# Channel attention block with depthwise convolution, Fourier branch, gated projection and residual

A Trainium2 kernel in raw Bass, and a series of changes to it. Each change is traced through the code, then its result is given.

Five instruction streams handle a batch of images, with a `Fori` loop on each but GpSimd's and semaphores as the only order between them. The work of an image is a fixed list of units that PE, ACT and DVE all follow in order, and each unit that uses the PE takes the next of three PSUM slots in `pslot`, two banks each. PE raises `filled` when a unit's result is complete, and the engine that reads it raises that slot's `emptied`. Units named `A` reduce the next image's pixel chunks in the middle of the current image's transforms; the chunks arrive in two `xs` slots and are split into high and low parts in `fxh` and `fxl`. The units `P0` and `P1` form the final projection, which DVE adds to the residual in `xs` before SP stores it.

## The inputs

The reference program's inputs, by name, type and shape:

~~~text
x: float32 [16, 512, 64, 64]
L0_conv_reduce_w: float32 [256, 512]
L0_conv_reduce_b: float32 [256]
L0_conv_dw_w: float32 [256, 1, 3, 3]
L0_conv_dw_b: float32 [256]
L0_conv_bn_gamma: float32 [256]
L0_conv_bn_beta: float32 [256]
L0_conv_bn_mean: float32 [256]
L0_conv_bn_var: float32 [256]
L0_conv_gate_w1: float32 [32, 256]
L0_conv_gate_b1: float32 [32]
L0_conv_gate_w2: float32 [256, 32]
L0_conv_gate_b2: float32 [256]
L0_conv_temperature: float32 [8, 1, 1]
L0_conv_post_w: float32 [512, 512]
L0_conv_post_b: float32 [512]
~~~

## The kernel

This version passes the check below. Parts that the changes do not touch are left out, as marked.

~~~python
from contextlib import ExitStack
import numpy as np
import concourse.bass as bass
from concourse import mybir
F32 = mybir.dt.float32
F32R = mybir.dt.float32r
ALU = mybir.AluOpType
ACT = mybir.ActivationFunctionType
AX_X = mybir.AxisListType.X
P = 128
S = 64
CH = 512
NCH = S * S // CH
BN_EPS = 1e-5
NORM_EPS = 1e-12
TAPS = [0, 1, 2, 3, 5, 6, 7, 8]
CONV_ROWS = 16
NCONV = S // CONV_ROWS
CONV_OPS = len(TAPS) * 2
CONV_EARLY = 16
CONV_PER_POST = [4, 3]
TSLOTS = 4
PSLOTS = 3
# ... lines 24 to 50 left out
def conv_before(p):
    return min(CONV_EARLY + sum(CONV_PER_POST[n % 2] for n in range(p)), CONV_OPS * NCONV)
def unit_order(with_next):
    order = [("CS", 0), ("T1", 0), ("R1", 0)]
    next_chunk = 0
    def reduce_next():
        nonlocal next_chunk
        if with_next:
            order.append(("A", next_chunk))
        next_chunk += 1
# ... lines 61 to 68 left out
    for j in range(8 + 3):
        if j < 8:
            order.append(("T2", j))
        if 1 <= j < 9:
            order.append(("D2", j - 1))
        if 2 <= j < 10:
            order.append(("T3", j - 2))
        if 3 <= j:
            order.append(("D3", j - 3))
        if j in (0, 3, 6, 9):
            reduce_next()
    order += [("W", 0), ("T4", 0), ("T4", 1)]
    reduce_next()
    order += [("D4", 0)]
    for i in range(8):
        if 1 <= i < 7:
# ... lines 85 to 91 left out
def build(nc, x, reduce_wt, dw, channel, bias_out, gate_w1t, gate_b1, gate_w2t, post_wt, fourier, identity, out):
    B = x.shape[0]
    KT = x.shape[1] // P
    CT = reduce_wt.shape[2] // P
    HG = gate_w1t.shape[2]
    order, order_last = unit_order(True), unit_order(False)
    PRE = NCH
    PER = len(order)
# ... lines 100 to 110 left out
    with ExitStack() as ctx:
        def sb(name, shape, dt=F32):
            return ctx.enter_context(nc.sbuf_tensor(name, shape, dt))
        def psum(name, shape):
            return ctx.enter_context(nc.psum_tensor(name, shape, F32))
        def sem(name):
            return ctx.enter_context(nc.semaphore(name))
        padded = sb("padded", [P, CT, S + 2, S + 2])
        xr = sb("xr", [P, CT, S + 1, S])
        EW = (S // 2 + 1) * S + 2
        eh = sb("eh", [P, CT, EW], F32R)
        el = sb("el", [P, CT, EW], F32R)
        Y = sb("Y", [P, CT, S, S])
# ... lines 124 to 137 left out
        Z = sb("Z", [P, 8, 3, S])
# ... lines 139 to 175 left out
        pw_raw = tt[:, 1].rearrange("p (t n) -> p t n", t=CT)
        pslot = psum("pslot", [P, PSLOTS, 1024])
        pgram = psum("pgram", [P, 512])
        psmall = psum("psmall", [P, 512])
        consts_in = sem("consts_in")
        xs_full = [sem(f"xs_full{k}") for k in range(2)]
        stored = [sem(f"stored{k}") for k in range(2)]
        cleared = sem("cleared")
        prep_act = sem("prep_act")
        prep_dve = sem("prep_dve")
        filled = sem("filled")
        emptied = [sem(f"emptied{k}") for k in range(PSLOTS)]
        gate_mm = sem("gate_mm")
# ... lines 189 to 215 left out
        def position(u, b, last):
            return PRE + (place_last if last else place)[u] + PER * b
        def slot(u, last):
            return (PRE + (place_last if last else place)[u]) % PSLOTS
        def wait_filled(eng, u, b, last=False):
            eng.wait_ge(filled, position(u, b, last) + 1)
        def wait_emptied(eng, u, b, last=False):
            n = PRE + (place_last if last else place)[u]
            eng.wait_ge(emptied[n % PSLOTS], n // PSLOTS + 1 + (PER // PSLOTS) * b)
        block = ctx.enter_context(nc.Block())
        def conv_view(ct, j, tap):
            dy, dx = tap // 3, tap % 3
            r = CONV_ROWS * j + dy
            return padded[:, ct, r:r + CONV_ROWS, dx:dx + S]
        def conv_out(ct, j):
            return xr[:, ct, CONV_ROWS * j:CONV_ROWS * (j + 1), 0:S]
        SMALL_STEPS = {}
        SMALL_NAMES = ["tot", "tsq", "nmaxed", "rn", "rnt", "rdiag0", "rdiag", "edge0", "edge1", "gplus", "gate",
                       "scores", "nmax", "rsum", "attn"]
        SMALL_WEIGHTS = [1, 1, 1, 1, 1, 1, 1, 1, 1, 1, 1, 19, 1, 1, 8]
# ... lines 236 to 239 left out
        SMALL_PER = at
        def small_at(name, b):
            return SMALL_STEPS[name] + SMALL_PER * b
        E_PER = 2 * 3 * CT
        MIRRORED_PER = 5 * CT
        def mirrored_at(i):
            return MIRRORED_PER // CT * (i // 4) + (2, 3, 5)[i % 4]
        XS_PER = 3 * 64
        @block.sync
        def _(sp):
            for dst, src in ((wr_raw, reduce_wt), (dw_sb[:], dw), (cv[:], channel), (po_b[:], bias_out),
                             (g1_sb[:], gate_w1t), (g2_sb[:], gate_w2t), (gb1[:], gate_b1),
                             (pw1[:], post_wt[:, 0:CT]), (pw_raw, post_wt[:, CT:2 * CT]),
                             (dft[:], fourier), (ident[:], identity)):
                sp.dma_start(dst, src).then_inc(consts_in, 16)
            def pixels(t, b, start, n):
                return t[b].rearrange("(t p) h w -> p t (h w)", p=P)[:, :, start:start + n]
            def load_x(b, k):
                sp.dma_start(xs[:, k % 2], pixels(x, b, CH * k, CH)).then_inc(xs_full[k % 2], 16)
            HALF = CH // 2
            LOWER = S * S // 2
            def load_res(b, k):
                for a in range(2):
                    sp.dma_start(xs[:, k % 2, :, HALF * a:HALF * (a + 1)],
                                 pixels(x, b, HALF * k + LOWER * a, HALF)).then_inc(xs_full[k % 2], 16)
            for k in range(NCH):
                if k >= 2:
                    sp.wait_ge(x_low, k - 1)
                load_x(0, k)
            def batch(b, last, more):
                if not last:
                    for k in range(2, NCH):
                        sp.wait_ge(x_low, k - 1 + NCH * (b + 1))
                        load_x(b + 1, k)
                    for k in range(2):
                        sp.wait_ge(x_low, NCH - 1 + k + NCH * (b + 1))
                        load_res(b, k)
                for k in range(NCH):
                    wait_emptied(sp, ("P1", k), b, last)
                    for a in range(2):
                        sp.dma_start(pixels(out, b, HALF * k + LOWER * a, HALF),
                                     xs[:, k % 2, :, HALF * a:HALF * (a + 1)]).then_inc(stored[k % 2], 16)
                    if k >= 1 and k + 1 < NCH:
                        sp.wait_ge(stored[(k - 1) % 2], 32 * ((k - 1) // 2 + 1) + 32 * (NCH // 2) * b)
                        load_res(b, k + 1)
                for k in range(2):
                    sp.wait_ge(stored[k], 32 * (NCH // 2) + 32 * (NCH // 2) * b)
                    if more:
                        load_x(b + 2, k)
            for k in range(2):
                sp.wait_ge(x_low, NCH - 1 + k)
                load_x(1, k)
            with sp.Fori(0, B - 2) as b:
                batch(b, False, True)
            batch(B - 2, False, False)
            for k in range(2):
                load_res(B - 1, k)
            batch(B - 1, True, False)
        @block.gpsimd
        def _(pool):
            nc.gpsimd.memset(padded[:, :, 0:S + 2:S + 1, :], 0.0).then_inc(cleared, 1)
            nc.gpsimd.memset(padded[:, :, 1:S + 1, 0:S + 2:S + 1], 0.0).then_inc(cleared, 1)
            nc.gpsimd.memset(attn[:], 0.0).then_inc(cleared, 1)
            nc.gpsimd.memset(ones[:], 1.0).then_inc(cleared, 1)
        @block.tensor
        def _(pe):
            pe.wait_ge(consts_in, 16 * 11)
            pe.wait_ge(cleared, 4)
            def split_product(dst, w, v, first=True, last=True):
                for n, (a, c) in enumerate(((0, 0), (0, 1), (1, 0))):
                    mm = nc.tensor.matmul(dst, w[a], v[c], start=first and n == 0, stop=last and n == 2,
                                          skip_group_check=True)
                return mm
            def reduce_chunk(k, slot_k, x_count):
                pe.wait_ge(x_low, x_count)
                for m in range(CT):
                    for t in range(KT):
                        cols = slice(P * m, P * (m + 1))
                        mm = split_product(pslot[:, slot_k, CH * m:CH * (m + 1)], (wrh[:, t, cols], wrl[:, t, cols]),
                                           (fxh[:, t, :], fxl[:, t, :]), t == 0, t == KT - 1)
                mm.then_inc(filled, 1)
            pe.wait_ge(prep_act, 3)
            pe.wait_ge(prep_dve, 6)
            for k in range(NCH):
                if k >= PSLOTS:
                    pe.wait_ge(emptied[k % PSLOTS], k // PSLOTS)
                reduce_chunk(k, k % PSLOTS, k + 1)
            def rows_of(image, ct, row, n):
                return image[:, ct].rearrange("p h w -> p (h w)")[:, S * row:S * (row + n)]
            def batch(b, last):
                pl = place_last if last else place
                def begin(u, *sources):
                    n = PRE + pl[u]
                    need = {n % PSLOTS: n // PSLOTS}
                    for v in sources:
                        m = PRE + pl[v]
                        need[m % PSLOTS] = max(need.get(m % PSLOTS, 0), m // PSLOTS + 1)
                    for k in sorted(need):
                        pe.wait_ge(emptied[k], need[k] + (PER // PSLOTS) * b)
                    return n % PSLOTS
                def transposes(u, part, tiles=8, sources=()):
                    k = begin(u, *sources)
                    for n in range(tiles):
                        t = nc.tensor.transpose(pslot[:, k, P * n:P * (n + 1)], part(n), ident[:])
                    t.then_inc(filled, 1)
# ... lines 345 to 358 left out
                for u in (order_last if last else order):
# ... lines 360 to 382 left out
                        def gram(mm):
                            if q < 3:
                                pe.wait_ge(mirrored, mirrored_at(i) + MIRRORED_PER * b)
                                ta, tb = transposed[("T1", i)] % TSLOTS, transposed[("R1", i)] % TSLOTS
                                rows = slice(0, P if q < 2 else S)
                                for n in range(8 if q < 2 else 1):
                                    mm = nc.tensor.matmul(pgram[:, P * ct:P * (ct + 1)], tt[rows, ta, P * n:P * (n + 1)],
                                                          tt[rows, tb, P * n:P * (n + 1)], start=(i == 0 and n == 0),
                                                          stop=(q == 2), skip_group_check=True)
                            return mm
                        transform(u, ("T1", i), lambda n: D1, gram)
                    elif kind == "T2":
                        transposes(u, lambda n: rows_of(Y, ct, 16 * q + 2 * n, 2), sources=[("D1", 4 * ct + 3)])
                        if i == 1:
                            pe.wait_ge(hid_ready, b + 1)
                            for t in range(CT):
                                mm = nc.tensor.matmul(psmall[:, 1 + t:2 + t], g2_sb[:, P * t:P * (t + 1)], hid[:],
                                                      start=True, stop=True)
                            mm.then_inc(gate_mm, 1)
                    elif kind == "D2":
                        transform(u, ("T2", i), lambda n: D2S if q == 0 and n == 0 else D2)
                    elif kind == "T3":
                        if q == 0:
                            pe.wait_ge(z_re, ct + 1 + CT * b)
                        pe.wait_ge(z_done, i + 1 + 8 * b)
                        transposes(u, lambda n: Z[:, n, 1:3].rearrange("p r k -> p (r k)"))
                    elif kind == "D3":
                        transform(u, ("T3", i), lambda n: D3S if q == 0 and n == 0 else D3)
                    elif kind == "W":
                        pe.wait_ge(small, small_at("attn", b))
                        k = begin(u)
                        for t in range(CT):
                            mm = nc.tensor.matmul(pslot[:, k, 512 * t:512 * t + KT * P], attn[:, t, :],
                                                  pw1[:, t, :], start=True, stop=True)
                        mm.then_inc(filled, 1)
                    elif kind == "T4":
                        transposes(u, lambda n: Y[:, n // 4].rearrange("p k h -> p (k h)")[:, 4 * i + n % 4::32],
# ... lines 420 to 422 left out
                    else:
                        half = int(kind[1])
                        if i == 0 and half == 0:
                            wait_emptied(pe, ("W", 0), b, last)
                            pe.wait_ge(edge_ready, b + 1)
                            for o in range(KT):
                                for t in range(CT):
                                    for w in (wah, wal):
                                        mm = nc.tensor.matmul(psmall[:, 128 + 32 * o:160 + 32 * o],
                                                              w[:, t, P * o:P * (o + 1)].bitcast(F32), edge[:, t, :],
                                                              start=(t == 0 and w is wah), stop=(t == 1 and w is wal))
                            mm.then_inc(edge_mm, 1)
                            pe.wait_ge(e_low, 3 * CT * (b + 1))
                        k = begin(u, ("D4", i), ("W", 0))
                        for m in range(2):
                            o = 2 * half + m
                            dst = pslot[:, k, CH * m:CH * (m + 1)]
                            cols = slice(P * o, P * (o + 1))
                            for t in range(CT):
                                split_product(dst, (pwh[:, t, cols], pwl[:, t, cols]),
                                              (fxh[:, CT * (i % 2) + t, :], fxl[:, CT * (i % 2) + t, :]),
                                              first=(t == 0), last=False)
                            for t in range(CT):
                                w = (wah[:, t, cols], wal[:, t, cols])
                                split_product(dst[:, 0:CH // 2], w, [part[:, t, 4 * S * i:4 * S * (i + 1)] for part in (eh, el)],
                                              first=False, last=(t == CT - 1))
                                top = S * (S // 2 - 4 * i) + S
                                v = [part[:, t, top:top - CH // 2:-1] for part in (eh, el)]
                                mm = split_product(dst[:, CH // 2:CH], w, v, first=False, last=(t == CT - 1))
                        mm.then_inc(filled, 1)
            with pe.Fori(0, B - 1) as b:
                batch(b, False)
            batch(B - 1, True)
        @block.scalar
        def _(act):
            act.wait_ge(consts_in, 16 * 11)
            act.wait_ge(prep_dve, 1)
            nc.scalar.activation(t_b[:], t_a[:], ACT.Sqrt).then_inc(prep_act, 1)
            nc.scalar.activation(wrh[:], wr_raw, ACT.Copy).then_inc(prep_act, 1)
            nc.scalar.activation(pwh[:], pw_raw, ACT.Copy).then_inc(prep_act, 1)
            act.wait_ge(cleared, 4)
            def split_high(k, full_count, count):
                if count:
                    act.wait_ge(filled, count)
                act.wait_ge(xs_full[k % 2], full_count)
                nc.scalar.activation(fxh[:], xs[:, k % 2], ACT.Copy).then_inc(x_high, 1)
            def pad_chunk(k, slot_k):
                for m in range(CT):
                    a = nc.scalar.activation(
                        padded[:, m, 1 + 8 * k:9 + 8 * k, 1:S + 1],
                        pslot[:, slot_k, CH * m:CH * (m + 1)].rearrange("p (h w) -> p h w", w=S),
                        ACT.Identity, bias=cv[:, REDUCE_B, m:m + 1])
                a.then_inc(emptied[slot_k], 1)
            def centre(j):
                for t in range(CT):
                    nc.scalar.activation(conv_out(t, j), conv_view(t, j, 4), ACT.Copy,
                                         scale=dw_sb[:, t, 4:5]).then_inc(centred, 1)
            def relu(j, base):
                act.wait_ge(tapped, CONV_OPS * (j + 1) + base)
                for t in range(CT):
                    nc.scalar.activation(conv_out(t, j), conv_out(t, j), ACT.Relu, scale=bn_s[:, t:t + 1],
                                         bias=bn_b[:, t:t + 1], accum_out=sums[:, t, j:j + 1]).then_inc(relu_done, 1)
            def squares(j, base):
                act.wait_ge(relu_done, CT * (j + 1) + base)
                for t in range(CT):
                    for half in range(2):
                        n = 2 * (CT * j + t) + half
                        if not (isinstance(base, int) and base + n == 0):
                            act.wait_ge(stats, n + 2 * base)
                        r = CONV_ROWS * j + 8 * half
                        nc.scalar.activation(pgram[:].rearrange("p (h w) -> p h w", w=S), xr[:, t, r:r + 8, :],
                                             ACT.Square, accum_out=ssq[:, t, 2 * j + half:2 * j + half + 1]).then_inc(stats, 1)
            for k in range(NCH):
                split_high(k, 16 * (k // 2 + 1), k)
                act.wait_ge(filled, k + 1)
                pad_chunk(k, k % PSLOTS)
                act.wait_ge(emptied[k % PSLOTS], k // PSLOTS + 1)
                if k % 2 == 1:
                    centre(k // 2)
            act.wait_ge(prep_dve, 4)
            for j in range(NCONV):
                relu(j, 0)
                squares(j, 0)
            def batch(b, last):
                wait = lambda u: wait_filled(act, u, b, last)
                done_taps = CONV_OPS * NCONV * (b + 1)
                done_relu = NCONV * CT * (b + 1)
                relu_at = [next(p for p in range(2 * NCH) if conv_before(p) >= CONV_OPS * (j + 1))
                           for j in range(NCONV)]
                def copy_tile(u):
                    k = slot(u, last)
                    nc.scalar.activation(tt[:, transposed[u] % TSLOTS, :], pslot[:, k, :],
                                         ACT.Copy).then_inc(emptied[k], 1)
                def split_next(k):
                    if not last and k < NCH:
                        position_before = position(("A", k - 1), b, last) + 1 if k else None
                        if k:
                            act.wait_ge(filled, position_before)
                        act.wait_ge(xs_full[k % 2], 64 + 16 * (k // 2 + 1) + XS_PER * b)
                        nc.scalar.activation(fxh[:], xs[:, k % 2], ACT.Copy).then_inc(x_high, 1)
                for u in (order_last if last else order):
                    kind, i = u
                    ct, q = i // 4, i % 4
                    if kind in ("CS", "T3", "R1"):
                        if kind == "R1":
                            at, n = (1024 * q, 1024) if q < 2 else (2048, S + 2)
                            blk = 3 * ct + q
                            act.wait_ge(e_sum, 2 * (blk + 1) + E_PER * b)
                            nc.scalar.activation(eh[:, ct, at:at + n], tt[:, transposed[u] % TSLOTS, 0:n],
                                                 ACT.Copy).then_inc(e_high, 1)
                        if kind == "CS":
                            split_next(0)
                            act.wait_ge(small, small_at("tsq", b))
                            nc.scalar.activation(nrm[:], tsq[:], ACT.Sqrt).then_inc(nrm_ready, 1)
                            act.wait_ge(gate_mm, 1 + 2 * b)
                            nc.scalar.activation(hid[:], psmall[0:HG, 0:1], ACT.Relu, bias=gb1[:],
                                                 scale=1.0 / (S * S)).then_inc(hid_ready, 1)
                        continue
                    if kind in ("P0", "P1"):
                        p = 2 * i + int(kind[1])
                        if p == 0:
                            act.wait_ge(edge_mm, b + 1)
                            nc.scalar.activation(z0[:].rearrange("p a b -> p (a b)"), psmall[:, 128:256],
                                                 ACT.Copy).then_inc(edge_out, 1)
                        for j in range(NCONV):
                            if not last and p == relu_at[j]:
                                relu(j, done_taps)
                                squares(j, done_relu)
                        continue
                    wait(u)
                    k = slot(u, last)
                    if kind in ("T1", "T2", "T4"):
                        copy_tile(u)
                    elif kind == "A":
                        pad_chunk(i, k)
                        split_next(i + 1)
                        if i in (3, 4, 6, 7):
                            wait_emptied(act, ("A", i), b)
                            if i == 3:
                                wait_emptied(act, ("A", 2), b)
                                centre(0)
                            elif i == 4:
                                centre(1)
                            elif i == 6:
                                wait_emptied(act, ("A", 5), b)
                                wait_emptied(act, ("A", 4), b)
                                centre(2)
                            else:
                                centre(3)
                    elif kind == "D1":
                        dst = Y[:, ct, :, 16 * q:16 * q + 16].rearrange("p k (n a) -> p k n a", a=2)
                        src = pslot[:, k, :].rearrange("p (n k a) -> p k n a", n=8, a=2)
                        nc.scalar.activation(dst, src, ACT.Copy).then_inc(emptied[k], 1)
                    elif kind == "D2":
                        v = pslot[:, k, :].rearrange("p (n r k) -> p n r k", n=8, r=2)
                        if i >= 1:
                            wait(("T3", i - 1))
                        nc.scalar.activation(Z[:, :, 0:2, :], v, ACT.Copy).then_inc(emptied[k], 1)
                        wait_emptied(act, u, b, last)
                        if q == 0:
                            nc.scalar.activation(packed[:], Z[:, 0, 0:2, 0:S:32], ACT.Square).then_inc(packed_sq, 1)
                            act.wait_ge(packed_sq, ct + 1 + CT * b)
                        act.wait_ge(z_im, i + 1 + 8 * b)
                        nc.scalar.activation(Z[:, :, 0:2, :], Z[:, :, 0:2, :], ACT.Square).then_inc(sq_ready, 1)
                        if i == 1:
                            act.wait_ge(gate_mm, 2 + 2 * b)
                            for t in range(CT):
                                a = nc.scalar.activation(gexp[:, t:t + 1], psmall[:, 1 + t:2 + t], ACT.Exp,
                                                         scale=-1.0, bias=ng_b2[:, t:t + 1])
                            a.then_inc(gexp_ready, 1)
                        if i == 3:
                            act.wait_ge(small, small_at("nmax", b))
                            for t in range(CT):
                                a = nc.scalar.activation(expd[:, t, :], scores[:, t, :], ACT.Exp,
                                                         bias=nmax[:, t:t + 1], accum_out=esum[:, t:t + 1])
                                a.then_inc(exp_ready, 1)
                    elif kind == "D3":
                        dst = Y[:, ct, 16 * q:16 * q + 16, :].rearrange("p k h -> p (k h)")
                        nc.scalar.activation(dst, pslot[:, k, :], ACT.Copy).then_inc(emptied[k], 1)
                    elif kind == "W":
                        nc.scalar.activation(wah[:].rearrange("p a b -> p (a b)"), pslot[:, k, :], ACT.Copy,
                                             scale=0.5).then_inc(w_high, 1)
                    elif kind == "D4":
                        if i == 0:
                            act.wait_ge(small, small_at("gate", b))
                        for t in range(CT):
                            a = nc.scalar.activation(
# ... lines 610 to 616 left out
        def _(dve):
            dve.wait_ge(consts_in, 16 * 11)
            nc.vector.tensor_scalar(t_a[:], cv[:, BN_VAR, :], BN_EPS, None, ALU.add).then_inc(prep_dve, 1)
            nc.vector.tensor_scalar(ng_b2[:], cv[:, GATE_B2, :], -1.0, None, ALU.mult)
            dve.wait_ge(prep_act, 1)
# ... lines 622 to 632 left out
            def split_low(k, count):
                dve.wait_ge(x_high, count)
                nc.vector.tensor_tensor(fxl[:], xs[:, k % 2], fxh[:].bitcast(F32), ALU.subtract).then_inc(x_low, 1)
            def conv_step(n, base, centre_base, chunks=None):
                j, tap, t = n // CONV_OPS, TAPS[n % CONV_OPS // CT], n % CT
                if n % CONV_OPS == 0:
                    dve.wait_ge(centred, CT * (j + 1) + centre_base)
                    if chunks is not None:
                        c = min(2 * j + 2, NCH - 1)
                        dve.wait_ge(emptied[c % PSLOTS], c // PSLOTS + 1)
                if n >= CT:
                    dve.wait_ge(tapped, n - CT + 1 + base)
                nc.vector.scalar_tensor_tensor(out=conv_out(t, j), in0=conv_view(t, j, tap),
                                               scalar=dw_sb[:, t, tap:tap + 1], in1=conv_out(t, j),
                                               op0=ALU.mult, op1=ALU.add).then_inc(tapped, 1)
            for k in range(NCH):
                if k:
# ... lines 650 to 653 left out
            def batch(b, last):
# ... lines 655 to 659 left out
                def step(ins, name=None, wait_for=True):
                    count[0] += 1
                    ins.then_inc(small, 1)
                    if name is not None:
                        assert SMALL_STEPS[name] == count[0], (name, count[0])
                    if wait_for:
                        dve.wait_ge(small, count[0] + SMALL_PER * b)
                def e_block(blk, b):
                    u = ("R1", blk // 3 * 4 + blk % 3)
                    before = made.index(u) - TSLOTS
                    if before >= 0:
                        v = made[before]
                        wait((used_by[v[0]], v[1]))
                    t, r = blk // 3, 16 * (blk % 3)
                    n = 16 if r < 32 else 2
                    dst = tt[:, transposed[u] % TSLOTS, 0:S * n].rearrange("p (h w) -> p h w", w=S)
                    top = S - r
                    nc.vector.tensor_tensor(dst[:, :, 1:S], xr[:, t, r:r + n, 1:S],
                                            xr[:, t, top:top - n:-1, S - 1:0:-1], ALU.add).then_inc(e_sum, 1)
                    nc.vector.tensor_tensor(dst[:, :, 0], xr[:, t, r:r + n, 0],
                                            xr[:, t, top:top - n:-1, 0], ALU.add).then_inc(e_sum, 1)
                def conv_early(n):
                    if last:
                        return
                    for _ in range(n):
                        if early[0] < CONV_EARLY:
                            conv_step(early[0], conv_base, centre_base)
                            early[0] += 1
                for u in (order_last if last else order):
                    kind, i = u
                    ct, q = i // 4, i % 4
                    k = slot(u, last)
                    if kind == "A":
                        if i + 1 < NCH:
                            wait(u)
                            split_low(i + 1, i + 2 + NCH * (b + 1))
                    elif kind == "CS":
                        if not last:
                            split_low(0, 1 + NCH * (b + 1))
                        dve.wait_ge(stats, 2 * NCONV * CT * (b + 1))
                        step(nc.vector.tensor_reduce(tot[:], sums[:], AX_X, ALU.add), "tot")
                        step(nc.vector.tensor_reduce(tsq[:], ssq[:], AX_X, ALU.add), "tsq")
                        dve.wait_ge(nrm_ready, b + 1)
                        step(nc.vector.tensor_scalar(nrm[:], nrm[:], NORM_EPS, None, ALU.max))
                        step(nc.vector.reciprocal(rn[:], nrm[:]), "rn")
# ... lines 705 to 711 left out
                        nc.vector.tensor_copy(cscale[:].rearrange("p a b -> p (a b)"),
                                              pslot[:, k, 0:CT * P]).then_inc(emptied[k], 1)
                    elif kind == "R1":
                        blk = 3 * ct + q
# ... lines 716 to 728 left out
                        dve.sem_inc(emptied[k], 1)
                        if q != 1:
                            nc.vector.tensor_scalar(tt[0:S, tb, 0:P], tt[0:S, tb, 0:P], 0.5, None,
                                                    ALU.mult).then_inc(mirrored, 1)
                        if blk + 1 < 3 * CT:
                            e_block(blk + 1, b)
                        if i == 6:
                            dve.wait_ge(e_low, 3 * CT * (b + 1))
                            step(nc.vector.tensor_tensor(edge[:], eh[:, :, 32 * S:0:-S].bitcast(F32),
                                                         el[:, :, 32 * S:0:-S].bitcast(F32), ALU.add), "edge0")
                            step(nc.vector.tensor_tensor(edge[:], edge[:], eh[:, :, 33 * S:S:-S].bitcast(F32),
                                                         ALU.subtract), "edge1")
                            nc.vector.tensor_tensor(edge[:], edge[:], el[:, :, 33 * S:S:-S].bitcast(F32),
                                                    ALU.subtract).then_inc(edge_ready, 1)
                    elif kind == "D2":
# ... lines 744 to 747 left out
                        dve.wait_ge(sq_ready, i + 1 + 8 * b)
                        nc.vector.tensor_tensor(Z[:, :, 1, :], Z[:, :, 0, :], Z[:, :, 1, :],
                                                ALU.subtract).then_inc(z_done, 1)
                        if q == 0:
                            dve.wait_ge(z_done, i + 1 + 8 * b)
                            nc.vector.tensor_copy(Z[:, 0, 1:3, 0:S:32], packed[:]).then_inc(z_re, 1)
                        if i == 2:
                            dve.wait_ge(gexp_ready, b + 1)
                            step(nc.vector.tensor_scalar(gplus[:], gexp[:], 1.0, None, ALU.add), "gplus")
                            step(nc.vector.reciprocal(gate[:], gplus[:]), "gate")
                            wait(("D1", 6))
                            wait_emptied(dve, ("CS", 0), b, last)
                            for t in range(CT):
                                for g in range(4):
                                    rows = slice(32 * g, 32 * g + 32)
                                    step(nc.vector.tensor_copy(gram_b[rows, t, :],
                                                               pgram[rows, P * t + 32 * g:P * t + 32 * g + 32]),
                                         wait_for=(t == CT - 1 and g == 3))
                            for t in range(CT):
                                step(nc.vector.transpose(gram_t[:, t, :], gram_b[:, t, :]), wait_for=(t == CT - 1))
                            step(nc.vector.tensor_tensor(gram_b[:], gram_b[:], gram_t[:], ALU.add))
                            for t in range(CT):
                                for g in range(4):
                                    rows = slice(32 * g, 32 * g + 32)
                                    step(nc.vector.scalar_tensor_tensor(
                                        out=scores[rows, t, :], in0=gram_b[rows, t, :],
                                        scalar=rnt[rows, t:t + 1], in1=cscale[rows, t, 32 * g:32 * g + 32],
                                        op0=ALU.mult, op1=ALU.mult), wait_for=(t == CT - 1 and g == 3))
                            step(nc.vector.tensor_reduce(nmax[:], scores[:], AX_X, ALU.max, negate=True), "nmax")
                        if i == 4:
                            dve.wait_ge(exp_ready, 2 * (b + 1))
                            step(nc.vector.reciprocal(rsum[:], esum[:]), "rsum")
                            for t in range(CT):
                                for g in range(4):
                                    rows = slice(32 * g, 32 * g + 32)
                                    step(nc.vector.tensor_scalar(attn[rows, t, 32 * g:32 * g + 32], expd[rows, t, :],
                                                                 rsum[rows, t:t + 1], None, ALU.mult), wait_for=False)
                    elif kind == "T3":
                        wait(u)
                        nc.vector.tensor_copy(tt[:, transposed[u] % TSLOTS, :], pslot[:, k, :]).then_inc(emptied[k], 1)
                        conv_early(2 if i == 7 else 1)
                    elif kind == "W":
# ... lines 790 to 794 left out
                    elif kind == "D4":
                        dve.wait_ge(f_high, i + 1 + NCH * b)
                        for t in range(CT):
                            low = nc.vector.scalar_tensor_tensor(
                                out=fxl[:, CT * (i % 2) + t, :], in0=pslot[:, k, CH * t:CH * (t + 1)],
                                scalar=gate[:, t:t + 1],
                                in1=fxh[:, CT * (i % 2) + t, :].bitcast(F32),
                                op0=ALU.mult, op1=ALU.subtract)
                        low.then_inc(emptied[k], 1)
                    elif kind in ("P0", "P1"):
                        half = int(kind[1])
                        if half == 0:
                            dve.wait_ge(xs_full[i % 2], (64 if last else 128) + 32 * (i // 2 + 1) + XS_PER * b)
                            if i == 0:
                                dve.wait_ge(edge_out, b + 1)
                            low = xs[:, i % 2, :, CH // 2:CH:S]
                            nc.vector.tensor_tensor(low, low, z0[:, :, 4 * i:4 * i + 4], ALU.add).then_inc(edge_added, 1)
                            dve.wait_ge(edge_added, i + 1 + NCH * b)
                        wait(u)
                        for m in range(2):
                            o = 2 * half + m
                            add = nc.vector.scalar_tensor_tensor(
                                out=xs[:, i % 2, o, :], in0=pslot[:, k, CH * m:CH * (m + 1)],
                                scalar=po_b[:, o:o + 1], in1=xs[:, i % 2, o, :],
                                op0=ALU.add, op1=ALU.add)
                        add.then_inc(emptied[k], 1)
                        if not last:
                            p = 2 * i + half
# ... lines 823 to 829 left out
_VECTORS = ["reduce_b", "dw_b", "bn_gamma", "bn_beta", "bn_mean", "bn_var", "gate_b2"]
def kernel(**inputs):
# ... lines 832 to 834 left out
    mid, cin = a["reduce_w"].shape
    def tiles(v):
        return v.reshape(-1, P).T
    def weight(w):
        return w.T.reshape(-1, P, w.shape[0]).transpose(1, 0, 2)
# ... lines 840 to 855 left out
    for name, v in layout.items():
        v = np.ascontiguousarray(v)
        arrays[f"in_{name}"] = v
        args[name] = nc.dram_tensor(f"in_{name}", v.shape, mybir.dt.from_np(v.dtype), kind="ExternalInput").ap()
    out = nc.dram_tensor("out_y", a["x"].shape, F32, kind="ExternalOutput").ap()
# ... lines 861 to 864 left out
~~~

## The check

Each version is built for the chip and then run in the instruction-level simulator with its race detector on. The run must end, and the outputs must be finite and agree with the reference within bounds. A version can fail by a data race (a PSUM bank conflict among them), a semaphore race, a deadlock, NaN or inf, wrong values, a read of memory that it has not written, or a refusal by the build. The simulator fills memory that was never written with NaN and refuses most reads of bytes that still belong to an earlier tile.

## Change 1, to the kernel above

This one passes the check and is taken as given; some later changes start from it.

~~~diff
--- before.py
+++ after.py
@@ -179,7 +179,8 @@
         psmall = psum("psmall", [P, 512])
         consts_in = sem("consts_in")
         xs_full = [sem(f"xs_full{k}") for k in range(2)]
-        stored = [sem(f"stored{k}") for k in range(2)]
+        res_full = [[sem(f"res_full{h}{k}") for k in range(2)] for h in range(2)]
+        stored = [[sem(f"stored{h}{k}") for k in range(2)] for h in range(2)]
         cleared = sem("cleared")
         prep_act = sem("prep_act")
         prep_dve = sem("prep_dve")
@@ -244,7 +245,8 @@
         MIRRORED_PER = 5 * CT
         def mirrored_at(i):
             return MIRRORED_PER // CT * (i // 4) + (2, 3, 5)[i % 4]
-        XS_PER = 3 * 64
+        XS_PER = 16 * (NCH // 2)
+        RES_PER = 32 * (NCH // 2)
         @block.sync
         def _(sp):
             for dst, src in ((wr_raw, reduce_wt), (dw_sb[:], dw), (cv[:], channel), (po_b[:], bias_out),
@@ -258,10 +260,13 @@
                 sp.dma_start(xs[:, k % 2], pixels(x, b, CH * k, CH)).then_inc(xs_full[k % 2], 16)
             HALF = CH // 2
             LOWER = S * S // 2
-            def load_res(b, k):
+            def rows(t, b, k, half, a):
+                return pixels(t, b, HALF * k + LOWER * a, HALF)[:, 2 * half:2 * half + 2]
+            def summed(k, half, a):
+                return xs[:, k % 2, 2 * half:2 * half + 2, HALF * a:HALF * (a + 1)]
+            def load_res(b, k, half):
                 for a in range(2):
-                    sp.dma_start(xs[:, k % 2, :, HALF * a:HALF * (a + 1)],
-                                 pixels(x, b, HALF * k + LOWER * a, HALF)).then_inc(xs_full[k % 2], 16)
+                    sp.dma_start(summed(k, half, a), rows(x, b, k, half, a)).then_inc(res_full[half][k % 2], 16)
             for k in range(NCH):
                 if k >= 2:
                     sp.wait_ge(x_low, k - 1)
@@ -273,17 +278,22 @@
                         load_x(b + 1, k)
                     for k in range(2):
                         sp.wait_ge(x_low, NCH - 1 + k + NCH * (b + 1))
-                        load_res(b, k)
+                        for half in range(2):
+                            load_res(b, k, half)
                 for k in range(NCH):
-                    wait_emptied(sp, ("P1", k), b, last)
-                    for a in range(2):
-                        sp.dma_start(pixels(out, b, HALF * k + LOWER * a, HALF),
-                                     xs[:, k % 2, :, HALF * a:HALF * (a + 1)]).then_inc(stored[k % 2], 16)
-                    if k >= 1 and k + 1 < NCH:
-                        sp.wait_ge(stored[(k - 1) % 2], 32 * ((k - 1) // 2 + 1) + 32 * (NCH // 2) * b)
-                        load_res(b, k + 1)
+                    for half in range(2):
+                        wait_emptied(sp, (f"P{half}", k), b, last)
+                        for a in range(2):
+                            sp.dma_start(rows(out, b, k, half, a),
+                                         summed(k, half, a)).then_inc(stored[half][k % 2], 16)
+                        n = 2 * k + half - 1
+                        if n >= 0 and n // 2 + 2 < NCH:
+                            kb, hb = n // 2, n % 2
+                            sp.wait_ge(stored[hb][kb % 2], 32 * (kb // 2 + 1) + RES_PER * b)
+                            load_res(b, kb + 2, hb)
                 for k in range(2):
-                    sp.wait_ge(stored[k], 32 * (NCH // 2) + 32 * (NCH // 2) * b)
+                    for half in range(2):
+                        sp.wait_ge(stored[half][k], RES_PER * (b + 1))
                     if more:
                         load_x(b + 2, k)
             for k in range(2):
@@ -293,7 +303,8 @@
                 batch(b, False, True)
             batch(B - 2, False, False)
             for k in range(2):
-                load_res(B - 1, k)
+                for half in range(2):
+                    load_res(B - 1, k, half)
             batch(B - 1, True, False)
         @block.gpsimd
         def _(pool):
@@ -518,7 +529,7 @@
                         position_before = position(("A", k - 1), b, last) + 1 if k else None
                         if k:
                             act.wait_ge(filled, position_before)
-                        act.wait_ge(xs_full[k % 2], 64 + 16 * (k // 2 + 1) + XS_PER * b)
+                        act.wait_ge(xs_full[k % 2], 16 * (k // 2 + 1) + XS_PER * (b + 1))
                         nc.scalar.activation(fxh[:], xs[:, k % 2], ACT.Copy).then_inc(x_high, 1)
                 for u in (order_last if last else order):
                     kind, i = u
@@ -694,8 +705,6 @@
                             wait(u)
                             split_low(i + 1, i + 2 + NCH * (b + 1))
                     elif kind == "CS":
-                        if not last:
-                            split_low(0, 1 + NCH * (b + 1))
                         dve.wait_ge(stats, 2 * NCONV * CT * (b + 1))
                         step(nc.vector.tensor_reduce(tot[:], sums[:], AX_X, ALU.add), "tot")
                         step(nc.vector.tensor_reduce(tsq[:], ssq[:], AX_X, ALU.add), "tsq")
@@ -732,6 +741,8 @@
                                                     ALU.mult).then_inc(mirrored, 1)
                         if blk + 1 < 3 * CT:
                             e_block(blk + 1, b)
+                        if i == 1 and not last:
+                            split_low(0, 1 + NCH * (b + 1))
                         if i == 6:
                             dve.wait_ge(e_low, 3 * CT * (b + 1))
                             step(nc.vector.tensor_tensor(edge[:], eh[:, :, 32 * S:0:-S].bitcast(F32),
@@ -803,13 +814,13 @@
                         low.then_inc(emptied[k], 1)
                     elif kind in ("P0", "P1"):
                         half = int(kind[1])
-                        if half == 0:
-                            dve.wait_ge(xs_full[i % 2], (64 if last else 128) + 32 * (i // 2 + 1) + XS_PER * b)
-                            if i == 0:
-                                dve.wait_ge(edge_out, b + 1)
-                            low = xs[:, i % 2, :, CH // 2:CH:S]
-                            nc.vector.tensor_tensor(low, low, z0[:, :, 4 * i:4 * i + 4], ALU.add).then_inc(edge_added, 1)
-                            dve.wait_ge(edge_added, i + 1 + NCH * b)
+                        dve.wait_ge(res_full[half][i % 2], 32 * (i // 2 + 1) + RES_PER * b)
+                        if i == 0 and half == 0:
+                            dve.wait_ge(edge_out, b + 1)
+                        tiles = slice(2 * half, 2 * half + 2)
+                        low = xs[:, i % 2, tiles, CH // 2:CH:S]
+                        nc.vector.tensor_tensor(low, low, z0[:, tiles, 4 * i:4 * i + 4], ALU.add).then_inc(edge_added, 1)
+                        dve.wait_ge(edge_added, 2 * i + half + 1 + 2 * NCH * b)
                         wait(u)
                         for m in range(2):
                             o = 2 * half + m
~~~

## Change 2, on top of change 1

~~~diff
--- before.py
+++ after.py
@@ -75,7 +75,7 @@
             order.append(("T3", j - 2))
         if 3 <= j:
             order.append(("D3", j - 3))
-        if j in (0, 3, 6, 9):
+        if j in (1, 3, 6, 8):
             reduce_next()
     order += [("W", 0), ("T4", 0), ("T4", 1)]
     reduce_next()
@@ -444,22 +444,23 @@
                                                               start=(t == 0 and w is wah), stop=(t == 1 and w is wal))
                             mm.then_inc(edge_mm, 1)
                             pe.wait_ge(e_low, 3 * CT * (b + 1))
-                        k = begin(u, ("D4", i), ("W", 0))
-                        for m in range(2):
-                            o = 2 * half + m
-                            dst = pslot[:, k, CH * m:CH * (m + 1)]
-                            cols = slice(P * o, P * (o + 1))
-                            for t in range(CT):
-                                split_product(dst, (pwh[:, t, cols], pwl[:, t, cols]),
-                                              (fxh[:, CT * (i % 2) + t, :], fxl[:, CT * (i % 2) + t, :]),
-                                              first=(t == 0), last=False)
+                        k = begin(u, ("W", 0))
+                        banks = [(pslot[:, k, CH * m:CH * (m + 1)], slice(P * (2 * half + m), P * (2 * half + m + 1)))
+                                 for m in range(2)]
+                        for dst, cols in banks:
                             for t in range(CT):
                                 w = (wah[:, t, cols], wal[:, t, cols])
                                 split_product(dst[:, 0:CH // 2], w, [part[:, t, 4 * S * i:4 * S * (i + 1)] for part in (eh, el)],
-                                              first=False, last=(t == CT - 1))
+                                              first=(t == 0), last=False)
                                 top = S * (S // 2 - 4 * i) + S
                                 v = [part[:, t, top:top - CH // 2:-1] for part in (eh, el)]
-                                mm = split_product(dst[:, CH // 2:CH], w, v, first=False, last=(t == CT - 1))
+                                split_product(dst[:, CH // 2:CH], w, v, first=(t == 0), last=False)
+                        wait_emptied(pe, ("D4", i), b, last)
+                        for dst, cols in banks:
+                            for t in range(CT):
+                                mm = split_product(dst, (pwh[:, t, cols], pwl[:, t, cols]),
+                                                   (fxh[:, CT * (i % 2) + t, :], fxl[:, CT * (i % 2) + t, :]),
+                                                   first=False, last=(t == CT - 1))
                         mm.then_inc(filled, 1)
             with pe.Fori(0, B - 1) as b:
                 batch(b, False)
@@ -541,8 +542,9 @@
                             act.wait_ge(e_sum, 2 * (blk + 1) + E_PER * b)
                             nc.scalar.activation(eh[:, ct, at:at + n], tt[:, transposed[u] % TSLOTS, 0:n],
                                                  ACT.Copy).then_inc(e_high, 1)
+                            if i == 1:
+                                split_next(0)
                         if kind == "CS":
-                            split_next(0)
                             act.wait_ge(small, small_at("tsq", b))
                             nc.scalar.activation(nrm[:], tsq[:], ACT.Sqrt).then_inc(nrm_ready, 1)
                             act.wait_ge(gate_mm, 1 + 2 * b)
@@ -555,6 +557,9 @@
                             act.wait_ge(edge_mm, b + 1)
                             nc.scalar.activation(z0[:].rearrange("p a b -> p (a b)"), psmall[:, 128:256],
                                                  ACT.Copy).then_inc(edge_out, 1)
+                            if not last:
+                                wait_emptied(act, ("A", 7), b)
+                                centre(3)
                         for j in range(NCONV):
                             if not last and p == relu_at[j]:
                                 relu(j, done_taps)
@@ -567,19 +572,17 @@
                     elif kind == "A":
                         pad_chunk(i, k)
                         split_next(i + 1)
-                        if i in (3, 4, 6, 7):
+                        if i in (3, 4, 6):
                             wait_emptied(act, ("A", i), b)
                             if i == 3:
                                 wait_emptied(act, ("A", 2), b)
                                 centre(0)
                             elif i == 4:
                                 centre(1)
-                            elif i == 6:
+                            else:
                                 wait_emptied(act, ("A", 5), b)
                                 wait_emptied(act, ("A", 4), b)
                                 centre(2)
-                            else:
-                                centre(3)
                     elif kind == "D1":
                         dst = Y[:, ct, :, 16 * q:16 * q + 16].rearrange("p k (n a) -> p k n a", a=2)
                         src = pslot[:, k, :].rearrange("p (n k a) -> p k n a", n=8, a=2)
~~~

The change shifts two reduce chunks in the order, issues the `wah`/`wal` products before the `pwh`/`pwl` ones, and moves `split_next(0)` and `centre(3)`. Two things are to be checked: whether the start flags on the two column halves of each `dst` bank preserve every partial sum already there, and whether `centre(3)` follows chunk 7's writes to `padded` and precedes the taps that wait on `centred`.

A slot of `pslot` has 1024 fp32 columns, so each `dst` of 512 columns is exactly one 2 KiB bank, and both column halves lie in it. `split_product` starts where `first` holds and `n == 0`. Per bank PE issues the lower half for `t == 0` with a start, the upper half for `t == 0` with a start, the lower half for `t == 1`, then the upper half for `t == 1`. By the Trainium skill's PSUM page, a start clears the written-bits of the whole bank on the quadrants written, and a matmul without a start overwrites where the bit is clear. The weights have 128 columns, so all four quadrants are hit. The upper half's start clears the bits of columns 0 to 255, and the lower half's first `t == 1` product overwrites the `t == 0` sum there.

`centre(3)` follows `wait_emptied(act, ("A", 7), b)`, and taps of `j == 3` wait for `centred` at `CT * 4` above its base, so that place holds. The `pwh` products then add to a lower half that lacks one channel tile's `wah`/`wal` term, so output rows 0 to 31 are wrong.

Verdict: it gives wrong values.

Result: the version gave wrong values.

~~~text
output 0 (16, 512, 64, 64): relative error 2.244e-02 (under 2e-2 is asked for); farthest at (2, 207, 28, 24): 2.0688300132751465 for 2.4498143196105957
~~~

## Change 3, on top of change 1

~~~diff
--- before.py
+++ after.py
@@ -75,7 +75,7 @@
             order.append(("T3", j - 2))
         if 3 <= j:
             order.append(("D3", j - 3))
-        if j in (0, 3, 6, 9):
+        if j in (1, 3, 6, 9):
             reduce_next()
     order += [("W", 0), ("T4", 0), ("T4", 1)]
     reduce_next()
@@ -444,22 +444,23 @@
                                                               start=(t == 0 and w is wah), stop=(t == 1 and w is wal))
                             mm.then_inc(edge_mm, 1)
                             pe.wait_ge(e_low, 3 * CT * (b + 1))
-                        k = begin(u, ("D4", i), ("W", 0))
-                        for m in range(2):
-                            o = 2 * half + m
-                            dst = pslot[:, k, CH * m:CH * (m + 1)]
-                            cols = slice(P * o, P * (o + 1))
-                            for t in range(CT):
-                                split_product(dst, (pwh[:, t, cols], pwl[:, t, cols]),
-                                              (fxh[:, CT * (i % 2) + t, :], fxl[:, CT * (i % 2) + t, :]),
-                                              first=(t == 0), last=False)
+                        k = begin(u, ("W", 0))
+                        banks = [(pslot[:, k, CH * m:CH * (m + 1)], slice(P * (2 * half + m), P * (2 * half + m + 1)))
+                                 for m in range(2)]
+                        for dst, cols in banks:
                             for t in range(CT):
                                 w = (wah[:, t, cols], wal[:, t, cols])
                                 split_product(dst[:, 0:CH // 2], w, [part[:, t, 4 * S * i:4 * S * (i + 1)] for part in (eh, el)],
-                                              first=False, last=(t == CT - 1))
+                                              first=(t == 0), last=False)
                                 top = S * (S // 2 - 4 * i) + S
                                 v = [part[:, t, top:top - CH // 2:-1] for part in (eh, el)]
-                                mm = split_product(dst[:, CH // 2:CH], w, v, first=False, last=(t == CT - 1))
+                                split_product(dst[:, CH // 2:CH], w, v, first=False, last=False)
+                        wait_emptied(pe, ("D4", i), b, last)
+                        for dst, cols in banks:
+                            for t in range(CT):
+                                mm = split_product(dst, (pwh[:, t, cols], pwl[:, t, cols]),
+                                                   (fxh[:, CT * (i % 2) + t, :], fxl[:, CT * (i % 2) + t, :]),
+                                                   first=False, last=(t == CT - 1))
                         mm.then_inc(filled, 1)
             with pe.Fori(0, B - 1) as b:
                 batch(b, False)
@@ -541,8 +542,9 @@
                             act.wait_ge(e_sum, 2 * (blk + 1) + E_PER * b)
                             nc.scalar.activation(eh[:, ct, at:at + n], tt[:, transposed[u] % TSLOTS, 0:n],
                                                  ACT.Copy).then_inc(e_high, 1)
+                            if i == 1:
+                                split_next(0)
                         if kind == "CS":
-                            split_next(0)
                             act.wait_ge(small, small_at("tsq", b))
                             nc.scalar.activation(nrm[:], tsq[:], ACT.Sqrt).then_inc(nrm_ready, 1)
                             act.wait_ge(gate_mm, 1 + 2 * b)
@@ -555,6 +557,9 @@
                             act.wait_ge(edge_mm, b + 1)
                             nc.scalar.activation(z0[:].rearrange("p a b -> p (a b)"), psmall[:, 128:256],
                                                  ACT.Copy).then_inc(edge_out, 1)
+                            if not last:
+                                wait_emptied(act, ("A", 7), b)
+                                centre(3)
                         for j in range(NCONV):
                             if not last and p == relu_at[j]:
                                 relu(j, done_taps)
@@ -578,8 +583,6 @@
                                 wait_emptied(act, ("A", 5), b)
                                 wait_emptied(act, ("A", 4), b)
                                 centre(2)
-                            else:
-                                centre(3)
                     elif kind == "D1":
                         dst = Y[:, ct, :, 16 * q:16 * q + 16].rearrange("p k (n a) -> p k n a", a=2)
                         src = pslot[:, k, :].rearrange("p (n k a) -> p k n a", n=8, a=2)
~~~

The change shifts one reduce chunk, issues the `wah`/`wal` products before the `pwh`/`pwl` ones with one start per bank, and moves `split_next(0)` and `centre(3)`. Two things are to be checked: whether the upper half of each `dst` bank begins from cleared written-bits without a start of its own, and whether the later `("D4", i)` wait still covers every read of `fxh` and `fxl`.

Each `dst` is 512 fp32 columns, one 2 KiB bank. Its first matmul is the lower half's `t == 0`, `n == 0` product, the only one with a start. The Trainium skill's PSUM page has a start clear the bits of the whole bank on the quadrants written, here all four. The upper half's first product therefore finds columns 256 to 511 clear and overwrites. Everything later, `t == 1` and the `pwh`/`pwl` products over all 512 columns, adds.

DVE's `D4` branch waits for `f_high`, writes `fxl` and raises `emptied` on its last write. `wait_emptied(pe, ("D4", i), b, last)` stands before the only loop of these units that reads `fxh` and `fxl`; the products ahead of it read `wah`, `wal`, `eh` and `el`. `filled` rises on the last `pwh`/`pwl` matmul.

ACT's `("R1", 1)` needs `e_sum` at `4 + E_PER * b`, met by `e_block(1)` in DVE's `("R1", 0)`, so `split_next(0)` precedes DVE's `split_low(0)` without a circle. `centre(3)` waits for `("A", 7)`. The shifted chunk at `j == 1` stays ahead of `("T3", 0)`.

Verdict: it passes the check.

Result: the version passed the check.

## Change 4, on top of change 1

~~~diff
--- before.py
+++ after.py
@@ -75,7 +75,7 @@
             order.append(("T3", j - 2))
         if 3 <= j:
             order.append(("D3", j - 3))
-        if j in (0, 3, 6, 9):
+        if j in (1, 3, 6, 8):
             reduce_next()
     order += [("W", 0), ("T4", 0), ("T4", 1)]
     reduce_next()
@@ -529,7 +529,7 @@
                         position_before = position(("A", k - 1), b, last) + 1 if k else None
                         if k:
                             act.wait_ge(filled, position_before)
-                        act.wait_ge(xs_full[k % 2], 16 * (k // 2 + 1) + XS_PER * (b + 1))
+                        act.wait_ge(xs_full[k % 2], 64 + 16 * (k // 2 + 1) + XS_PER * b)
                         nc.scalar.activation(fxh[:], xs[:, k % 2], ACT.Copy).then_inc(x_high, 1)
                 for u in (order_last if last else order):
                     kind, i = u
@@ -541,8 +541,9 @@
                             act.wait_ge(e_sum, 2 * (blk + 1) + E_PER * b)
                             nc.scalar.activation(eh[:, ct, at:at + n], tt[:, transposed[u] % TSLOTS, 0:n],
                                                  ACT.Copy).then_inc(e_high, 1)
+                            if i == 1:
+                                split_next(0)
                         if kind == "CS":
-                            split_next(0)
                             act.wait_ge(small, small_at("tsq", b))
                             nc.scalar.activation(nrm[:], tsq[:], ACT.Sqrt).then_inc(nrm_ready, 1)
                             act.wait_ge(gate_mm, 1 + 2 * b)
~~~

The change shifts two reduce chunks in the order, rewrites the `xs_full` threshold in `split_next`, and moves ACT's `split_next(0)` from `CS` to `("R1", 1)`. Two things are to be checked: whether the new threshold is reached exactly when chunk `k` of the next image has landed in `xs`, and whether `x_high` for chunk 0 is raised in time for `split_low(0)` without a circular wait.

`NCH` is 8, so `XS_PER` is `16 * 4`, or 64. The new threshold, `64 + 16 * (k // 2 + 1) + 64 * b`, equals `16 * (k // 2 + 1) + 64 * (b + 1)`. Each `load_x` adds 16 to `xs_full[k % 2]`, four per parity and image, and residual loads count on `res_full`. Images 0 to `b` supply `64 * (b + 1)`, and chunk `k` of the next image is load `k // 2 + 1` of its parity. SP waits for `x_low`, or for `stored` ahead of chunks 0 and 1 of image 2 and later, before it refills a slot, so the last 16 belong to that one transfer.

ACT's `("R1", 1)` waits for `e_sum` at `4 + E_PER * b`. DVE supplies counts 3 and 4 with `e_block(1)`, called in its `("R1", 0)` branch. `split_next(0)` then needs only chunk 0's load, which SP issues ahead of its own `batch` for this image, behind waits on earlier work alone. DVE asks for `x_high` in `split_low(0)`, inside its own `("R1", 1)`, and its `CS` branch no longer does. ACT thus depends on DVE's `("R1", 0)` and DVE's `("R1", 1)` on ACT, which is no circle. The shifted chunks keep their ascending numbers, and `j == 1` still precedes `("T3", 0)`.

Verdict: it passes the check.

Result: the version passed the check.

## Change 5, on top of change 3

~~~diff
--- before.py
+++ after.py
@@ -75,7 +75,7 @@
             order.append(("T3", j - 2))
         if 3 <= j:
             order.append(("D3", j - 3))
-        if j in (1, 3, 6, 9):
+        if j in (0, 3, 6, 9):
             reduce_next()
     order += [("W", 0), ("T4", 0), ("T4", 1)]
     reduce_next()
@@ -572,14 +572,14 @@
                     elif kind == "A":
                         pad_chunk(i, k)
                         split_next(i + 1)
-                        if i in (3, 4, 6, 7):
+                        if i in (3, 4, 6):
                             wait_emptied(act, ("A", i), b)
                             if i == 3:
                                 wait_emptied(act, ("A", 2), b)
                                 centre(0)
                             elif i == 4:
                                 centre(1)
-                            elif i == 6:
+                            else:
                                 wait_emptied(act, ("A", 5), b)
                                 wait_emptied(act, ("A", 4), b)
                                 centre(2)
~~~

The change returns a reduce chunk from `j == 1` to `j == 0` and drops ACT's `emptied` wait inside the `("A", 7)` unit. Two things are to be checked: whether the resulting order leaves every slot and `emptied` count reachable on all engines, and whether `centre(3)` still starts only after chunk 7's writes to `padded` have completed.

`reduce_next` numbers chunks with `next_chunk`, so a call at `j == 0` appends the same chunk after `("T2", 0)` rather than after `("D2", 0)`. The set of units and `PER` stay the same, and `slot`, `position` and `wait_emptied` read the same tables on every engine. An `A` unit raises `filled` once on PE and `emptied` once through `pad_chunk`, wherever it stands. The moved chunk's `x_low` comes from `split_low(i + 1)` in the preceding `A` unit, since chunks ascend, and it remains ahead of `("T3", 0)` at `j == 2`, where DVE runs `conv_early(1)`. Every count is reached from earlier units.

ACT's `("A", 7)` now runs `pad_chunk(7, k)` and `split_next(8)`, which does nothing because 8 is not below `NCH`. No `centre` call follows there, so the dropped wait guarded no read. `centre(3)` sits in the `p == 0` unit behind its own `wait_emptied(act, ("A", 7), b)`, and `pad_chunk` raises that count on its last activation. It reads `padded` rows 49 to 64, which are chunks 6 and 7; chunk 6 was waited for in `("A", 6)`. Taps of `j == 3` wait for `centred` at `CT * 4` above its base and come after both.

Verdict: it passes the check.

Result: the version passed the check.

## Change 6, to the kernel above

~~~diff
--- before.py
+++ after.py
@@ -751,6 +751,7 @@
                         if q == 0:
                             dve.wait_ge(z_done, i + 1 + 8 * b)
                             nc.vector.tensor_copy(Z[:, 0, 1:3, 0:S:32], packed[:]).then_inc(z_re, 1)
+                        conv_early(2 if i >= 1 else 0)
                         if i == 2:
                             dve.wait_ge(gexp_ready, b + 1)
                             step(nc.vector.tensor_scalar(gplus[:], gexp[:], 1.0, None, ALU.add), "gplus")
~~~

The change adds a `conv_early` call to DVE's `D2` branch, so that up to two more early convolution steps run there for each `i >= 1`. Two things are to be checked: whether `centred` for `centre(0)` can be reached without ACT needing DVE work placed after the new call, and whether the total of early steps stays at `CONV_EARLY`, so that the `tapped` counts agree with `conv_before`.

At `j == 2` the order appends `("T2", 2)`, `("D2", 1)`, `("T3", 0)`. DVE's `("D2", 1)` already holds a `conv_early(1)`, whose step 0 needs `centre(0)`, issued in ACT's `("A", 3)`. The kernel passes with that wait, so `("A", 3)` is appended at `j == 0` or before: the next site, `j == 3`, follows `("D2", 2)`, which DVE reaches only past `("D2", 1)` and whose `z_im` ACT must see first. The new call at `("D2", 1)` therefore also comes after `("A", 3)`. There ACT needs `filled`, chunk 4's load and the `emptied` counts of chunks 2 and 3, none of which waits for DVE work behind the new call.

`conv_early` steps only while `early[0] < CONV_EARLY`, which is 16. The new calls offer 2 steps for each `i` from 1 to 7, so 14, the `conv_early` call already in `D2` offers 1 for each, so 7, and the `T3` calls offer 7 + 2, so 9. The 30 offered are cut at 16, steps 0 to 15, all of row block 0, each raising `tapped` once. `conv_before(0)` is 16, and `relu(0, done_taps)` at `p == 0` waits for exactly `CONV_OPS`, 16, above its base.

Verdict: it passes the check.

Result: the version passed the check.
